# A change to a kernel

A Trainium2 kernel in raw Bass for eight cores. Each change is traced through the code before it is run; then its result is given, and at the end why.

## The inputs

From the reference program:

~~~python
kernel_name = 'mk_macaron_d1_jaxref_1024_a3c2a1'
def setup_inputs(seed: int = 0):
    np.random.seed(seed)
    _w = jnp.asarray
    def _L0_attn_setup():
        import jax, jax.numpy as jnp
        import numpy as np
        import math
        N_HEADS, D_HEAD, D_MODEL = (16, 64, 1024)
        B, S = (4, 2048)
        NEG_MASK = -100000.0
        key = jax.random.key(seed)
        ks = jax.random.split(key, 9)
        bound = math.sqrt(6.0 / (D_MODEL + D_HEAD))
        def w(k):
            return jax.random.uniform(k, (N_HEADS, D_MODEL, D_HEAD), jnp.float32, -bound, bound)
        return {'x': jax.random.normal(ks[0], (B, S, D_MODEL), jnp.float32), 'Q_w': w(ks[1]), 'Q_b': jnp.zeros((N_HEADS, D_HEAD), jnp.float32), 'K_w': w(ks[2]), 'K_b': jnp.zeros((N_HEADS, D_HEAD), jnp.float32), 'V_w': w(ks[3]), 'V_b': jnp.zeros((N_HEADS, D_HEAD), jnp.float32), 'O_w': jax.random.uniform(ks[4], (N_HEADS, D_HEAD, D_MODEL), jnp.float32, -bound, bound), 'O_b': jnp.zeros((D_MODEL,), jnp.float32)}
    _L0_attn_in = _L0_attn_setup()
    def _L0_ffn_setup():
        import jax, jax.numpy as jnp
        import numpy as np
        D_MODEL, D_FF, RANK = (1024, 4096, 256)
        B, S = (4, 4096)
        key = jax.random.key(seed)
        ks = jax.random.split(key, 7)
        return {'x': jax.random.normal(ks[0], (B, S, D_MODEL), dtype=jnp.float32), 'U1': jax.random.normal(ks[1], (D_MODEL, RANK), dtype=jnp.float32) * 0.02, 'V1': jax.random.normal(ks[2], (RANK, D_FF), dtype=jnp.float32) * 0.02, 'b1': jnp.zeros((D_FF,), dtype=jnp.float32), 'U2': jax.random.normal(ks[3], (D_FF, RANK), dtype=jnp.float32) * 0.02, 'V2': jax.random.normal(ks[4], (RANK, D_MODEL), dtype=jnp.float32) * 0.02, 'b2': jnp.zeros((D_MODEL,), dtype=jnp.float32)}
    _L0_ffn_in = _L0_ffn_setup()
    _d = {
        "L0_attn_x": _L0_attn_in["x"],
        "L0_attn_Q_w": _L0_attn_in["Q_w"],
        "L0_attn_Q_b": _L0_attn_in["Q_b"],
        "L0_attn_K_w": _L0_attn_in["K_w"],
        "L0_attn_K_b": _L0_attn_in["K_b"],
        "L0_attn_V_w": _L0_attn_in["V_w"],
        "L0_attn_V_b": _L0_attn_in["V_b"],
        "L0_attn_O_w": _L0_attn_in["O_w"],
        "L0_attn_O_b": _L0_attn_in["O_b"],
        "L0_ffn_U1": _L0_ffn_in["U1"],
        "L0_ffn_V1": _L0_ffn_in["V1"],
        "L0_ffn_b1": _L0_ffn_in["b1"],
        "L0_ffn_U2": _L0_ffn_in["U2"],
        "L0_ffn_V2": _L0_ffn_in["V2"],
        "L0_ffn_b2": _L0_ffn_in["b2"],
    }
    _x0 = _d["L0_attn_x"]
    _d["L0_attn_x"] = jax.random.normal(jax.random.fold_in(jax.random.key(seed), 1), (8, 2048, 1024), dtype=_x0.dtype)
    del _x0
    return _d
~~~

## The kernel

This version passes the check below. Parts that the changes do not touch are left out, as marked.

~~~python
import numpy as np
import ml_dtypes
import concourse.bass as bass
import concourse.mybir as mybir
from concourse.bass_utils import run_bass_kernel_spmd
F32 = mybir.dt.float32
BF16 = mybir.dt.bfloat16
AF = mybir.ActivationFunctionType
OP = mybir.AluOpType
AX = mybir.AxisListType
S = 2048
D = 1024
NM = D // 128
NP = 8
RK = 256
DF = 4096
NF = DF // 128
TC = 512
NCH = S // TC
EPS = 1e-5
KB = 1024
C_B1, C_B2, C_QB, C_KB, C_OB, NCOL = 0, 32, 40, 48, 56, 64
class Queue:
# ... lines 24 to 29 left out
    def need(self, *tokens):
        for t in tokens:
            if t is None:
                continue
            if isinstance(t, list):
                self.need(*t)
                continue
            sem, val = t
            if self.passed.get(id(sem), 0) >= val:
                continue
            self.passed[id(sem)] = val
            self.items.append(lambda e, sem=sem, val=val: e.wait_ge(sem, val))
    def do(self, fn):
        self.n += 1
        self.items.append(lambda e, fn=fn: fn(e).then_inc(self.sem, 1))
        return (self.sem, self.n)
    def run(self, fn):
        self.items.append(fn)
# ... lines 48 to 52 left out
class Landing:
    def __init__(self, nc, name):
        self.sem = nc.alloc_semaphore("d_" + name)
        self.n = 0
    def load(self, q, out, src):
        self.n += 16
        q.items.append(lambda e, out=out, src=src: e.dma_start(out, src).then_inc(self.sem, 16))
        return (self.sem, self.n)
def build_nc(debug=()):
    nc = bass.Bass("TRN2", target_bir_lowering=False, dynamic_dma_scratch_size=2048)
    def dram(name, shape, dt=F32, kind="ExternalInput"):
        return nc.dram_tensor(name, shape, dt, kind=kind).ap()
    d_x = dram("x", [NCH, 128, NM, TC])
    d_u1 = dram("u1", [2, 128, 4, RK])
    d_v1 = dram("v1", [8, 128, 2, 512])
    d_u2 = dram("u2", [8, 128, 4, RK])
    d_v2 = dram("v2", [2, 128, D])
    d_wq = dram("wq", [NP, 128, NM, 128])
    d_wk = dram("wk", [NP, 128, NM, 128])
    d_wv = dram("wv", [NP, 128, NM, 128])
    d_wo = dram("wo", [NM, 128, NP, 128])
    d_cols = dram("cols", [128, NCOL])
# ... lines 75 to 85 stand in the diff
    def region(size):
        o = pos[0]
        pos[0] += size
        assert pos[0] <= 229344, pos[0]
        return o
    def at(name, shape, dt, off):
        return nc.alloc_sbuf_tensor_at(name, [128] + shape, dt, offset=off)
    R_X, R_YB, R_AT = region(64 * KB), region(32 * KB), region(32 * KB)
    R_V, R_QK, R_PT, R_W = region(24 * KB), region(24 * KB), region(8 * KB), region(16 * KB)
    R_SQ, R_RS, R_VAR = region(8 * KB), region(4 * KB), region(4 * KB)
    R_C = region(5 * KB)
    x = at("x", [NCH, NM, TC], F32, R_X)
    yb = at("yb", [NCH, NM, TC], BF16, R_YB)
    attn = at("attn", [NCH, NP, TC], BF16, R_AT)
    sq = at("sq", [NM, TC], BF16, R_SQ)
    rstd = at("rstd", [2, TC], F32, R_RS)
    var = at("var", [2, TC], F32, R_VAR)
# ... lines 103 to 109 stand in the diff
    mask = cbf[:, 2:4, :]
    epsc = small[:, 0:1]
    b2h = small[:, 1:9]
# ... lines 113 to 121 stand in the diff
    def load_x(c, i):
        t_x[c][i] = ld_x[c][i].load(SP, x[:, c, 2 * i:2 * i + 2, :], d_x[c, :, 2 * i:2 * i + 2, :])
    t_eps = POOL.do(lambda e: e.memset(epsc, EPS))
# ... lines 125 to 132 stand in the diff
        return q.do(lambda e: e.tensor_tensor(o, a, a, OP.mult))
    def ln_sum(b, tiles, ready):
        PE.need(bank_free[b])
        t = None
        for m in range(NM):
            PE.need(ready[m // 2])
            f = lambda e, m=m: e.matmul(ps[:, b, :], ones, tiles[:, m, :], start=(m == 0), stop=(m == NM - 1))
            if m < NM - 1:
                PE.run(f)
            else:
                t = PE.do(f)
        return t
    def ln_var(slot, b1, t1, b2, t2, free):
        return ln_var2(slot, b2, t2, ln_var1(slot, b1, t1, free))
    def ln_var1(slot, b1, t1, free):
        ACT.need(t1, free)
        bank_free[b1] = ACT.do(lambda e: e.activation(rstd[:, slot, :], ps[:, b1, :], AF.Square))
        return bank_free[b1]
    def ln_var2(slot, b2, t2, t_sq):
        DVE.need(t_sq, t2)
        bank_free[b2] = DVE.do(lambda e: e.tensor_tensor(var[:, slot, :], ps[:, b2, :], rstd[:, slot, :], OP.subtract))
        return bank_free[b2]
    def ln_rstd(lo, hi, ready):
        ACT.need(ready, t_eps)
        t = ACT.do(lambda e: e.activation(var[:, lo:hi, :], var[:, lo:hi, :], AF.Ln, bias=epsc))
        ACT.need(t)
        return ACT.do(lambda e: e.activation(rstd[:, lo:hi, :], var[:, lo:hi, :], AF.Exp, scale=-0.5))
# ... lines 160 to 172 left out
        t = DVE.do(lambda e: e.tensor_tensor(F["pb"][:, c % 2, m, :], ps[:, b, :], rstd[:, 0, :], OP.mult))
        bank_free[b] = t
# ... lines 175 to 185 left out
        bank_free[b] = None
# ... lines 187 to 195 left out
    def ffn_u2(F, g):
        c, fc = divmod(g, NF)
        PE.need(F["t_gelu"][g], F["t_u2w"][fc // 4])
        t = None
        for m in range(2):
            if fc == 0:
                PE.need(bank_free[3 + m])
            f = lambda e, m=m: e.matmul(ps[:, 3 + m, :], F["u2"][:, fc, 128 * m:128 * (m + 1)],
                                        F["hb"][:, g % 4, :], start=(fc == 0), stop=(fc == NF - 1))
            if m == 0:
                PE.run(f)
# ... lines 207 to 209 left out
        if fc == NF - 1:
            DVE.need(t, F["qm_free"][c % 2])
            t0 = DVE.do(lambda e: e.tensor_scalar(F["qm"][:, c % 2, 0, :], ps[:, 3, :], 0.5, None, OP.mult))
            ACT.need(t, F["qm_free"][c % 2])
            t1 = ACT.do(lambda e: e.activation(F["qm"][:, c % 2, 1, :], ps[:, 4, :], AF.Copy, scale=0.5))
            bank_free[3], bank_free[4] = t0, t1
            F["t_qm"][c] = [t0, t1]
    def ffn_v2(F, c, m, b):
        PE.need(F["t_qm"][c], F["t_v2"], bank_free[b])
        PE.run(lambda e: e.matmul(ps[:, b, :], F["v2"][:, 0, 128 * m:128 * (m + 1)], F["qm"][:, c % 2, 0, :],
                                  start=True, stop=False))
        t = PE.do(lambda e: e.matmul(ps[:, b, :], F["v2"][:, 1, 128 * m:128 * (m + 1)], F["qm"][:, c % 2, 1, :],
# ... lines 222 to 235 stand in the diff
    v2b = at("v2b", [2, D], BF16, R_PT + 4 * KB)
    v1b = at("v1b", [8, 2, 512], BF16, R_AT)
    u2b = at("u2b", [NF, RK], BF16, R_AT + 16 * KB)
    NST = 6
    stg = at("stg", [NST, 1024], F32, R_V)
# ... lines 241 to 246 stand in the diff
    def stage(src):
        i = st_n[0] % NST
        st_n[0] += 1
        SP.need(st_free[i])
        return i, ld_st[i].load(SP, stg[:, i, :], src)
    u1_st = [stage(d_u1[i].rearrange("p c r -> p (c r)")) for i in range(2)]
# ... lines 253 to 259 stand in the diff
        w_in["u2", j] = stage(d_u2[j].rearrange("p c r -> p (c r)"))
    def cast_v1u2(j):
        i, t = w_in["v1", j]
        DVE.need(t)
        st_free[i] = F1["t_v1"][j] = DVE.do(lambda e, i=i: e.tensor_copy(
            v1b[:, j].rearrange("p a f -> p (a f)"), stg[:, i, :]))
        i, t = w_in["u2", j]
        POOL.need(t)
        st_free[i] = F1["t_u2w"][j] = POOL.do(lambda e, i=i: e.tensor_copy(
            u2b[:, 4 * j:4 * j + 4, :].rearrange("p c r -> p (c r)"), stg[:, i, :]))
# ... lines 270 to 283 stand in the diff
        u1_cast.append(DVE.do(lambda e, i=i: e.tensor_copy(
            u1b[:, 4 * i:4 * i + 4, :].rearrange("p c r -> p (c r)"), stg[:, u1_st[i][0], :])))
    PE.need(t_cb)
    for k in range(NM):
        PE.need(u1_cast[k // 4])
        f = lambda e, k=k: e.matmul(ps[:, 0, 0:RK], ones, u1b[:, k, :], start=(k == 0), stop=(k == NM - 1))
        if k < NM - 1:
            PE.run(f)
        else:
            t_cs = PE.do(f)
    ACT.need(t_eps)
    ACT.do(lambda e: e.activation(small[:, 25:26], epsc, AF.Ln))
    xb0 = yb[:, 0]
    cast0 = [ln_cast(0, 0, xb0, t_x[0][0])]
    DVE.need(t_cs)
    F1["t_u1"] = []
    for i in range(2):
        t = DVE.do(lambda e, i=i: e.tensor_tensor(
            u1b[:, 4 * i:4 * i + 4, :], stg[:, u1_st[i][0], :].rearrange("p (c r) -> p c r", c=4),
            ps[:, 0:1, 0:RK].broadcast_to([128, 4, RK]), OP.subtract))
        F1["t_u1"].append(t)
        st_free[u1_st[i][0]] = t
    bank_free[0] = t
    cast0 += [ln_cast(0, i, xb0, t_x[0][i]) for i in range(1, 4)]
    sq0 = [ln_square(ACT, i, xb0, cast0[i], None, sq) for i in range(4)]
    def pair_mm(b, lhs, tiles, i, ready):
        PE.need(ready)
        t = None
        for k in (2 * i, 2 * i + 1):
            f = lambda e, k=k: e.matmul(ps[:, b, :], lhs(k), tiles[:, k, :], start=(k == 0), stop=(k == NM - 1))
            if k < NM - 1:
                PE.run(f)
# ... lines 316 to 319 left out
    for i in range(4):
        t1 = pair_mm(5, lambda k: ones, xb0, i, cast0[i])
        if i == 3:
            t2 = pair_mm(6, lambda k: ones, sq, i, sq0[i])
        for m in range(2):
            tk[m] = pair_mm((7, 3)[m], lambda k, m=m: u1b[:, k, 128 * m:128 * (m + 1)], xb0, i, F1["t_u1"])
        if i < 3:
# ... lines 327 to 332 stand in the diff
    cast_v1u2(0)
    u1_evict(F1, 0, (7, 3), tk, t_r)
    load_v1u2(3)
    for i in range(2):
        load_x(1, i)
# ... lines 338 to 344 stand in the diff
        L.setdefault(("c", c), []).append(t)
        L.setdefault(("s", c), []).append(ln_square(DVE, i, yb[:, c], t, L.get("sq1f"), sq1))
    def ln1_stat(c, b1, b2):
        a = ln_sum(b1, yb[:, c], L["c", c])
# ... lines 349 to 371 stand in the diff
            t_yb[c] = L["y", c]
            L["rstd1_free"] = L["y", c]
    def f1_break(c, banks):
        lo = 0 if c + 1 < NCH else 1
        hi = 2 if c >= 1 else 1
        t = ln_rstd(lo, hi, [L.get(("v", c + 1)), L.get(("v2", c - 1))])
        if c >= 1:
            L["r2", c - 1] = t
        if c + 1 < NCH:
            tk = u1_chunk(F1, c + 1, banks, yb[:, c + 1], None)
            L["u1", c + 1] = tk
            u1_evict(F1, c + 1, banks, tk, t)
    L["u1", 0] = tk
    extra = {}
    def put(c, s, fn, *args):
        extra.setdefault(NF * c + s, []).append(lambda: fn(*args))
    for j in range(1, 8):
        put(0, 4 * j - 3, cast_v1u2, j)
    put(0, 1, load_v1u2, 4)
    put(0, 1, load_x, 1, 2)
    put(0, 5, load_v1u2, 5)
    put(0, 5, load_x, 1, 3)
    put(0, 9, load_v1u2, 6)
    put(0, 13, load_v1u2, 7)
    put(0, 17, load_v2)
    for i in range(4):
        put(0, 18 + i, load_x, 2, i)
        put(1, 5 + i, load_x, 3, i)
    for i, s in enumerate((18, 20, 23, 26)):
# ... lines 401 to 411 stand in the diff
            put(c, 20, ln1_stat, c + 1, 6, 7)
        put(c, 23, f1_break, c, (5, 6))
        for m in range(8):
            put(c, 26 + (3 * m) // 4, ln2_scale, c - 1, m)
    def stream(F, chunks, head=()):
        n = chunks * NF
# ... lines 418 to 423 left out
                u = g - 2
                if u % NF == 1:
                    ffn_u2(F, u - 1)
                if u % NF:
                    ffn_u2(F, u)
        assert not extra, extra.keys()
# ... lines 430 to 438 stand in the diff
    KM = [at(f"KM{i}", [S], BF16, R_QK + 12 * KB * i + 8 * KB) for i in range(2)]
    pt = at("pt", [4, 2, TC], BF16, R_PT)
    wqk = at("wqk", [2, NM, 128], BF16, R_W)
    wvb = at("wvb", [NM, 256], BF16, R_W + 4 * KB)
    wst = at("wst", [2, NM, 128], F32, R_W + 8 * KB)
    nsq_a = at("nsq_a", [4, TC], BF16, R_SQ)
    nsq_b = at("nsq_b", [4, TC], BF16, R_PT)
    LR = [at("LR0", [TC], F32, R_RS + 2 * KB), at("LR1", [TC], F32, R_VAR + 2 * KB)]
    ld_w = [Landing(nc, f"w{i}") for i in range(2)]
    w_stage_free = [None, None]
    t_w = {}
    wq_free = [None, None]
    wv_free = [None]
# ... lines 452 to 460 left out
        ab_n[0] += 1
        return 6 + ab_n[0] % 2
    def side_bank():
        return 6 + (ab_n[0] + 1) % 2
    def w_load(i, src, free=None):
        SP.need(w_stage_free[i], free)
# ... lines 467 to 493 stand in the diff
        PE.need(t_w["qk"[which], p], t_yb[ch], bank_free[b])
        t = None
        for k in range(NM):
            f = lambda e, k=k: e.matmul(ps[:, b, :], wqk[:, which, k, :], yb[:, ch, k, :],
                                        start=(k == 0), stop=(k == NM - 1))
            if k < NM - 1:
                PE.run(f)
                yield 1
            else:
                t = PE.do(f)
        if ch == NCH - 1:
            wq_free[which] = t
        n = nsq_n[0] % 4
        nsq_n[0] += 1
# ... lines 508 to 513 stand in the diff
                r = slice(64 * h, 64 * h + 64)
                toks.append(DVE.do(lambda e, r=r, h=h: e.tensor_scalar(
                    QZ[s][r, h, csl], ps[r, b, :], cols[r, C_QB + p:C_QB + p + 1], None, OP.add)))
        elif q is ACT:
            toks.append(ACT.do(lambda e: e.activation(
                KM[s][:, csl], ps[:, b, :], AF.Identity, bias=cols[:, C_KB + p:C_KB + p + 1])))
        else:
            toks.append(DVE.do(lambda e: e.tensor_scalar(
                KM[s][:, csl], ps[:, b, :], cols[:, C_KB + p:C_KB + p + 1], None, OP.add)))
        bank_free[b] = toks[-1]
        t_QK.setdefault(p, []).extend(toks)
        DVE.need(toks, nsq_free[n])
        if which == 0:
            for h in range(2):
                r = slice(64 * h, 64 * h + 64)
                tn = DVE.do(lambda e, r=r, h=h: e.tensor_tensor(
                    nsq[r, n, :], QZ[s][r, h, csl], QZ[s][r, h, csl], OP.mult))
        else:
            tn = DVE.do(lambda e: e.tensor_tensor(nsq[:, n, :], KM[s][:, csl], KM[s][:, csl], OP.mult))
        L["n", p, which, ch] = (n, tn)
        yield 1
    def norm(p, which, ch):
        n, tn = L["n", p, which, ch]
# ... lines 537 to 544 left out
        bank_free[b] = t
# ... lines 546 to 570 left out
        bank_free[b] = t
        t_nb[p] = t
        yield 1
    def v_proj(gr, kt0):
        b = main_bank()
        PE.need(t_w["v", gr], t_yb[kt0 // 4], bank_free[b])
        for kt in (kt0, kt0 + 1):
            o = 256 * (kt - kt0)
            for k in range(NM):
                f = lambda e, k=k, kt=kt, o=o: e.matmul(
                    ps[:, b, o:o + 256], yb[:, kt // 4, k, 128 * (kt % 4):128 * (kt % 4 + 1)],
                    wvb[:, k, :], start=(k == 0), stop=(k == NM - 1))
                if k < NM - 1:
                    PE.run(f)
                    if k % 2:
                        yield 1
                else:
                    t = PE.do(f)
                    if kt == kt0:
                        yield 1
        DVE.need(t, vslot_free[gr % 2], t_vb[0])
        dst = V[gr % 2][:, kt0:kt0 + 2, :, :].rearrange("p t a (h d) -> p (t a) h d", h=3)[:, :, 0:3:2, :]
        td = DVE.do(lambda e: e.tensor_tensor(
            dst, ps[:, b, :].rearrange("p (a h d) -> p a h d", a=4, h=2),
            vbr[:, :].rearrange("p (a h d) -> p a h d", a=4, h=2), OP.add))
        t_V[gr, kt0] = t_V[gr, kt0 + 1] = td
        bank_free[b] = td
        if kt0 == 14:
            wv_free[0] = t
        yield 1
    def norm_mid(p, main, which):
        u = 0
        for _ in main:
            yield 1
            u += 1
            if u == 4:
                for w, ch in which:
                    yield from norm(p, w, ch)
    def go(gen):
        for _ in gen:
            pass
# ... lines 612 to 630 stand in the diff
        ld_vb.load(SP, vbr[:, 0:256], d_vb[0:1, 256 * gr:256 * (gr + 1)].partition_broadcast(128))
# ... lines 632 to 638 stand in the diff
            r = slice(64 - 64 * h, 128 - 64 * h)
            POOL.need(POOL.drained())
            t_z.append(POOL.do(lambda e, h=h, r=r: e.memset(QZ[i][r, h, :], 0.0)))
        POOL.need(POOL.drained())
    def first_loads():
        w_stage_free[0] = w_stage_free[1] = L["sq1f"]
        for w in range(2):
            wqk_load(0, w)
# ... lines 647 to 663 stand in the diff
    stream(F1, NCH)
    qk_free[1] = t_z[:2]
    POOL.need(F1["t_u2"][127], F1["t_gelu"][127])
    q_zeros(0)
# ... lines 668 to 691 stand in the diff
    L["vbuse", 0] = t_V[0, 15]
    go(bound_out(0))
    qk_free[0] = t_z[2:]
    ORDER = [(0, 0), (1, 0), (0, 1), (1, 1), (2, 0), (2, 1), (3, 0), (3, 1)]
    ORDER7 = [(0, 0), (0, 1), (1, 0), (1, 1), (2, 0), (2, 1), (3, 0), (3, 1)]
    steps = []
    for p in range(NP):
        for it, (c, h) in enumerate(ORDER7 if p == NP - 1 else ORDER):
            n = 2 * c + 2
            for r in range(n):
                steps.append((p, c, h, r, n, 8 * p + it))
    t_s, t_e, t_av = {}, {}, {}
    LR_free = [L["rstd1_free"], L["rstd1_free"]]
# ... lines 705 to 707 left out
    def tile_cols(c, kt):
        return max(0, 128 * (kt - 4 * c))
    def qk_step(i):
        p, c, h, r, n, it = steps[i]
# ... lines 712 to 714 left out
        PE.need(t_e.get(i - 2), t_QK[p])
# ... lines 716 to 718 left out
        for j in range(2):
            kt = 2 * r + j
# ... lines 721 to 731 left out
        t_e[i] = ACT.do(lambda e: e.activation(
            pt[:, i % 4, :, lo:TC], ps[:, 2 * sl:2 * sl + 2, lo:TC], AF.Exp,
            bias=nbias[:, 2 * (p % 2) + h:2 * (p % 2) + h + 1], scale=0.125))
# ... lines 735 to 743 left out
    def av_step(i):
        p, c, h, r, n, it = steps[i]
        gr, pr = p // 2, p % 2
# ... lines 747 to 751 left out
        for j in range(2):
            kt = 2 * r + j
# ... lines 754 to 761 left out
        t_av[i] = t
# ... lines 763 to 772 left out
        def multiply():
            DVE.need(tn, t_sc)
            td = DVE.do(lambda e: e.tensor_tensor(attn[vr, c, p, :], ps[vr, b, :], LR[q][vr, :], OP.mult))
            bank_free[b] = td
            LR_free[q] = td
            t_at[p, c, h] = td
        later.setdefault(i + LAG + 1, []).append(invert)
        later.setdefault(i + LAG + 2, []).append(multiply)
        if i + 1 == len(steps) or steps[i + 1][0] != p:
            if p % 2:
                vslot_free[gr % 2] = [t]
    def window(p):
        gr = p // 2 + 1
        new = p % 2 == 0 and gr < 4
        more = p + 2 < NP
        mains = [(lambda w=w, ch=ch: qk_proj(p + 1, w, ch)) for w in range(2) for ch in range(4)]
        if gr < 4:
            mains += [(lambda kt=kt: v_proj(gr, kt)) for kt in range(8 * (p % 2), 8 * (p % 2) + 8, 2)]
        nm = [(lambda w=w, ch=ch: norm(p + 1, w, ch)) for w in range(2) for ch in range(4)]
        def last_norm():
            yield from nm[7]()
            bound(p + 1)
        side, after = {}, {}
        for n, at_main in enumerate((1, 2, 4, 5, 6, 7, 8) if gr < 4 else (1, 2, 3, 4, 5, 6, 7)):
            side[at_main] = nm[n]
# ... lines 798 to 807 stand in the diff
                    wv_load(gr, j)
            after[-1] = new_v
            after[1] = lambda: [wv_cast(gr, j) for j in range(2)]
        if more:
            after[4] = lambda: wqk_load(p + 2, 0)
# ... lines 813 to 823 stand in the diff
            u = 0
            for _ in mk():
                yield 1
                u += 1
                if u == 4 and n in side:
                    yield from side[n]()
            if n in after:
                after[n]()
        if gr == 4:
            yield 1
            yield from last_norm()
# ... lines 835 to 842 stand in the diff
    wos = at("wos", [3, NP, 128], F32, R_V)
    xb3 = [at("xb3a", [NM, TC], BF16, R_QK + 12 * KB), at("xb3b", [NM, TC], BF16, R_V)]
    u1c = at("u1c", [NM, RK], BF16, R_QK + 20 * KB)
    pb2 = at("pb2", [2, 2, TC], BF16, R_V + 8 * KB)
    v1c = at("v1c", [8, 2, 512], BF16, R_YB)
    u2c = at("u2c", [NF, RK], BF16, R_YB + 16 * KB)
    v2c = at("v2c", [2, D], BF16, R_V + 12 * KB)
# ... lines 850 to 856 stand in the diff
    def wo_load(m):
        SP.need(wos_free[m % 3], vslot_free[0])
        L["wo", m] = ld_wo[m % 3].load(SP, wos[:, m % 3], d_wo[m])
    def wo_cast(m, q):
        q.need(L["wo", m], wq_free, wv_free[0])
        wos_free[m % 3] = t_wo[m] = q.do(lambda e: e.tensor_copy(wo[:, m], wos[:, m % 3]))
    def o_proj(c, m, b=None):
        b = main_bank() if b is None else b
        PE.need(t_wo[m], bank_free[b])
        t = None
        for k in range(NP):
            PE.need([t_at[k, c, h] for h in range(2)])
            f = lambda e, k=k: e.matmul(ps[:, b, :], wo[:, m, k, :], attn[:, c, k, :],
                                        start=(k == 0), stop=(k == NP - 1))
            if k < NP - 1:
                PE.run(f)
                yield 1
# ... lines 874 to 877 left out
        t = DVE.do(lambda e: e.scalar_tensor_tensor(
            x[:, c, m, :], ps[:, b, :], cols[:, C_OB + m:C_OB + m + 1], x[:, c, m, :], OP.add, OP.add))
        bank_free[b] = t
        t_x2[c][m] = t
# ... lines 882 to 899 left out
    def window7():
# ... lines 901 to 906 left out
        b1 = main_bank()
        t1 = ln_sum(b1, xb3[0], L["c3", 0])
        for m in range(NM):
            yield 1
        t1 = ln_var1(0, b1, t1, None)
        for m in range(2, 4):
            yield from o_proj(1, m)
        b2 = main_bank()
# ... lines 915 to 942 left out
    win, acc, want = None, 0, 0
# ... lines 944 to 950 left out
    for i in range(len(steps) + LAG + 3):
        if i < len(steps):
            p, c, h, r, n, it = steps[i]
            k = i - 40 * p
            if k == 0:
                if win is not None:
                    pull(10 ** 6)
                if p == NP - 1:
                    L["ybend"] = wq_free
                    L["qk6"] = qk_free[1]
                    L["xb3f", 0] = qk_free[1]
                    L["xb3f", 1] = wos_free
                win = window(p) if p < NP - 1 else window7()
                acc = 0
            if (p, k) in hooks:
# ... lines 966 to 974 stand in the diff
                want = 0 if k < 9 else (k - 8) * 7.0
        for fn in later.pop(i, []):
            fn()
        tight = False
        if LAG <= i < len(steps) + LAG:
            j = i - LAG
            tight = steps[j][3] == 0 and j > 0 and steps[j - 1][4] == 2 and i < len(steps)
        if tight:
            pull(want)
        if LAG <= i < len(steps) + LAG:
            av_step(i - LAG)
        if i < len(steps) and not tight:
            pull(want)
    pull(10 ** 6)
    ob = [6, 7, 0, 1, 2, 3]
    F2["t_v2"] = None
    SP.need(t_av[len(steps) - 1], t_at[7, 3, 1])
    F2["t_v2"] = ld_sc[3].load(SP, v2c[:, :, :], s_v2)
    F2["qm_free"] = [[t_av[len(steps) - 1]], [t_av[len(steps) - 1]]]
    for b in range(4):
        bank_free[b] = t_e[len(steps) - 1 - (1 if (len(steps) - 1) % 2 != b // 2 else 0)]
    for g in range(-4, 0):
        F2["t_u2"][g] = t_av[len(steps) - 1]
    F2["pb_free"][1] = wos_free
# ... lines 999 to 1004 stand in the diff
        ld_out.load(SP, d_out[c, :, m, :], x[:, c, m, :])
    def f2_stat(c, b1, b2):
        a = ln_sum(b1, xb3[c % 2], L["c3", c])
        b = ln_sum(b2, sq, L["s3", c])
        L["sq3f"] = b
        L["v3", c] = ln_var(0, b1, a, b2, b, F2["rstd0_free"])
    def f2_break(c):
        t = ln_rstd(0, 1, L["v3", c + 1])
        tk = u1_chunk(F2, c + 1, (6, 7), xb3[(c + 1) % 2], None)
        L["xb3f", (c + 1) % 2] = tk
        u1_evict(F2, c + 1, (6, 7), tk, t)
    extra = {}
    for c in range(NCH):
        if c >= 1:
            for m in range(8):
                put(c, 4 + m, out_tile, c - 1, m, (7, 5, 6)[m % 3])
        if c + 1 < NCH:
            if c >= 1:
                for i in range(4):
# ... lines 1024 to 1029 stand in the diff
    SP.need((ld_out.sem, ld_out.n))
    with nc.Block() as blk:
        blk.sync(SP.play)
        blk.tensor(PE.play)
        blk.scalar(ACT.play)
        blk.vector(DVE.play)
        blk.gpsimd(POOL.play)
    return nc
def host_inputs(inputs):
    f = lambda n: np.asarray(inputs["L0_" + n])
    x = f("attn_x")
    def proj(w):
        w = w.transpose(1, 0, 2).reshape(NM, 128, NP, 128)
        return np.ascontiguousarray(w.transpose(2, 1, 0, 3))
    cols = np.zeros((128, NCOL), np.float32)
    for off, v in ((C_B1, f("ffn_b1")), (C_B2, f("ffn_b2")), (C_QB, f("attn_Q_b")), (C_KB, f("attn_K_b")),
                   (C_OB, f("attn_O_b"))):
        v = v.reshape(-1, 128).T
        cols[:, off:off + v.shape[1]] = v
    cbf = np.zeros((128, 4, 128), np.float32)
    cbf[:, 0] = 1.0 / D
    cbf[0:64, 1, 0:64] = 1.0
    cbf[64:128, 1, 64:128] = 1.0
    cbf[:, 2] = cbf[:, 3] = np.triu(np.ones((128, 128), np.float32))
    cf = np.zeros((128, 2, 128), np.float32)
    cf[0, 0, :] = -0.125
    cf[64, 1, :] = -0.125
    c = np.ascontiguousarray
    common = dict(
        u1=c(f("ffn_U1").reshape(2, 4, 128, RK).transpose(0, 2, 1, 3)),
        v1=c(f("ffn_V1").reshape(2, 128, 8, 512).transpose(2, 1, 0, 3)),
        u2=c(f("ffn_U2").reshape(8, 4, 128, RK).transpose(0, 2, 1, 3)),
        v2=c(f("ffn_V2").reshape(2, 128, D)),
# ... lines 1063 to 1069 stand in the diff
    nc = build_nc()
    res = run_bass_kernel_spmd(nc, in_maps, core_ids=list(range(8)))
    out = np.empty((8, S, D), np.float32)
    for b in range(8):
        out[b] = res.results[b]["out"].transpose(0, 3, 2, 1).reshape(S, D)
    return out
~~~

## The check

Each version is built for the chip and then run in the instruction-level simulator with its race detector on. The run must end, and the outputs must be finite and agree with the reference within bounds. A version can fail by a data race, a semaphore race, a deadlock, NaN or inf, wrong values, a read of memory that it has not written, or a refusal by the build. The simulator fills memory that was never written with NaN and refuses most reads of bytes that still belong to an earlier tile.

## Change 1, to the kernel above

~~~diff
--- before.py
+++ after.py
@@ -75,11 +75,13 @@
     d_vb = dram("vb", [1, D])
     d_cb = dram("cbf", [128, 4, 128], BF16)
     d_cf = dram("cf", [128, 2, 128])
+    d_of = dram("of", [128, 128])
     d_out = dram("out", [NCH, 128, NM, TC], kind="ExternalOutput")
     s_v1 = dram("sv1", [128, 8, 2, 512], BF16, "Internal")
     s_u2 = dram("su2", [128, NF, RK], BF16, "Internal")
     s_u1 = dram("su1", [128, NM, RK], BF16, "Internal")
     s_v2 = dram("sv2", [128, 2, D], BF16, "Internal")
+    s_mu = dram("smu", [NCH, TC], F32, "Internal")
     dbg = {n: dram("dbg_" + n, [NCH, 128, NM, TC], kind="ExternalOutput") for n in debug}
     PE, ACT, DVE, POOL, SP = (Queue(nc, n) for n in ("pe", "act", "dve", "pool", "sp"))
     pos = [2176]
@@ -103,7 +105,8 @@
     cbf = at("cb", [4, 128], BF16, R_C)
     sel = at("cfs", [2, 128], F32, R_C + KB)
     cols = at("cols", [NCOL], F32, R_C + 2 * KB)
-    small = at("small", [32], F32, R_C + 2 * KB + 256)
+    small = at("small", [40], F32, R_C + 2 * KB + 256)
+    onef = at("onef", [128], F32, R_C + 2 * KB + 448)
     vbr = at("vbr", [512], F32, R_C + 3 * KB)
     ones = cbf[:, 0, :]
     blk2 = cbf[:, 1, :]
@@ -113,9 +116,12 @@
     nmax = small[:, 9:17]
     ucol = small[:, 17:21]
     nbias = small[:, 21:25]
+    b2c = small[:, 26:34]
+    mb2 = small[:, 34:35]
+    rmc = small[:, 35:37]
     ps = nc.alloc_psum_tensor("ps", [128, 8, 512], F32)
     bank_free = {b: None for b in range(8)}
-    ld_cb, ld_cf, ld_cols, ld_vb = (Landing(nc, n) for n in ("cb", "cf", "cols", "vb"))
+    ld_cb, ld_cf, ld_of, ld_cols, ld_vb = (Landing(nc, n) for n in ("cb", "cf", "of", "cols", "vb"))
     t_cb = ld_cb.load(SP, cbf[:, :, :], d_cb)
     ld_x = [[Landing(nc, f"x{c}{i}") for i in range(4)] for c in range(NCH)]
     t_x = [[None] * 4 for _ in range(NCH)]
@@ -125,8 +131,8 @@
     def ln_cast(c, i, xb, x_ready, free=None, q=DVE):
         q.need(x_ready, free)
         return q.do(lambda e: e.tensor_copy(xb[:, 2 * i:2 * i + 2, :], x[:, c, 2 * i:2 * i + 2, :]))
-    def ln_square(q, i, xb, ready, free, buf):
-        o, a = buf[:, 2 * i:2 * i + 2, :], xb[:, 2 * i:2 * i + 2, :]
+    def ln_square(q, i, src, ready, free, buf):
+        o, a = buf[:, 2 * i:2 * i + 2, :], src[:, 2 * i:2 * i + 2, :]
         q.need(ready, free)
         if q is ACT:
             return q.do(lambda e: e.activation(o, a, AF.Square))
@@ -222,14 +228,14 @@
                                      start=False, stop=True))
         if m == NM - 1:
             F["qm_free"][c % 2] = t
-        DVE.need(t, t_b2h)
+        DVE.need(t, F["t_b2"], F["t_xin"][c, m])
         t = DVE.do(lambda e: e.scalar_tensor_tensor(
-            x[:, c, m, :], ps[:, b, :], b2h[:, m:m + 1], x[:, c, m, :], OP.add, OP.add))
+            x[:, c, m, :], ps[:, b, :], F["b2"][:, m:m + 1], x[:, c, m, :], OP.add, OP.add))
         bank_free[b] = t
         return t
     def new_ffn(**kw):
         F = dict(t_pb={}, t_gelu={}, t_u2={}, t_qm={}, pb_free=[None, None], qm_free=[None, None],
-                 rstd0_free=None)
+                 rstd0_free=None, t_xin={})
         F.update(kw)
         return F
     u1b = at("u1b", [NM, RK], BF16, R_PT)
@@ -241,6 +247,9 @@
     hb = at("hb", [4, TC], BF16, R_QK)
     pb = at("pb", [2, 2, TC], BF16, R_QK + 4 * KB)
     qm = at("qm", [2, 2, TC], BF16, R_QK + 8 * KB)
+    mu = at("mu", [2, TC], F32, R_QK + 20 * KB)
+    v2r = at("v2r", [2, D], BF16, R_W)
+    rmb = at("rmb", [2, 128], BF16, R_V + 23 * KB)
     ld_st = [Landing(nc, f"st{i}") for i in range(NST)]
     st_free = [None] * NST
     st_n = [0]
@@ -253,7 +262,8 @@
     for i in range(4):
         load_x(0, i)
     t_cols = ld_cols.load(SP, cols[:, :], d_cols)
-    F1 = new_ffn(u1=u1b, v1=v1b, u2=u2b, v2=v2b, hb=hb, pb=pb, qm=qm, t_v1=[None] * 8, t_u2w=[None] * 8)
+    t_of = ld_of.load(SP, onef[:, :], d_of)
+    F1 = new_ffn(b2=b2c, u1=u1b, v1=v1b, u2=u2b, v2=v2b, hb=hb, pb=pb, qm=qm, t_v1=[None] * 8, t_u2w=[None] * 8)
     w_in = {}
     def load_v1u2(j):
         w_in["v1", j] = stage(d_v1[j].rearrange("p a f -> p (a f)"))
@@ -270,14 +280,33 @@
     def load_v2():
         for r in range(2):
             w_in["v2", r] = stage(d_v2[r])
-    def cast_v2():
-        F1["t_v2"] = []
+    def center_v2():
+        F1["t_v2"], F1["t_v2r"] = [], []
         for r in range(2):
-            i, t = w_in["v2", r]
+            i, t_ld = w_in["v2", r]
+            POOL.need(t_ld)
+            F1["t_v2r"].append(POOL.do(lambda e, i=i, r=r: e.tensor_copy(v2r[:, r, :], stg[:, i, :])))
+            DVE.need(t_ld)
+            t = DVE.do(lambda e, i=i, r=r: e.tensor_reduce(rmc[:, r:r + 1], stg[:, i, :], AX.X, OP.add))
             DVE.need(t)
-            t = DVE.do(lambda e, i=i, r=r: e.tensor_copy(v2b[:, r, :], stg[:, i, :]))
-            st_free[i] = t
+            t = DVE.do(lambda e, r=r: e.tensor_scalar(rmc[:, r:r + 1], rmc[:, r:r + 1], 1.0 / D, None, OP.mult))
+            DVE.need(t, st_free[5])
+            t = DVE.do(lambda e, i=i, r=r: e.tensor_scalar(
+                v2b[:, r, :], stg[:, i, :], rmc[:, r:r + 1], None, OP.subtract))
             F1["t_v2"].append(t)
+            st_free[i] = [t, F1["t_v2r"][r]]
+            t = DVE.do(lambda e, r=r: e.tensor_copy(rmb[:, r, :], rmc[:, r:r + 1].broadcast_to([128, 128])))
+            F1["t_v2"].append(t)
+    def center_b2():
+        DVE.need(t_b2h)
+        t = DVE.do(lambda e: e.tensor_reduce(small[:, 37:38], b2h, AX.X, OP.add))
+        PE.need(t, t_of, bank_free[6])
+        t = PE.do(lambda e: e.matmul(ps[:, 6, 0:1], onef[:, :], small[:, 37:38], start=True, stop=True))
+        DVE.need(t)
+        t = DVE.do(lambda e: e.tensor_copy(mb2, ps[:, 6, 0:1]))
+        bank_free[6] = t
+        DVE.need(t)
+        F1["t_b2"] = DVE.do(lambda e: e.tensor_scalar(b2c, b2h, mb2, None, OP.subtract))
     u1_cast = []
     for i in range(2):
         DVE.need(u1_st[i][1])
@@ -327,6 +356,14 @@
             pair_mm(6, lambda k: ones, sq, i, sq0[i])
     sq_free = t2
     t_r = ln_rstd(0, 1, ln_var(0, 5, t1, 6, t2, None))
+    t_mu = {}
+    ld_mu = [Landing(nc, f"mu{i}") for i in range(2)]
+    def keep_mean(c, b, tok):
+        DVE.need(tok, L.get(("mud", c - 2)))
+        t_mu[c] = DVE.do(lambda e: e.tensor_copy(mu[:, c % 2, :], ps[:, b, :]))
+        bank_free[b] = [bank_free[b], t_mu[c]]
+    L = {"sqf": sq_free, ("c", 0): cast0}
+    keep_mean(0, 5, t1)
     ACT.do(lambda e: e.activation(small[:, 25:26], epsc, AF.Gelu_apprx_tanh))
     for j in range(3):
         load_v1u2(j)
@@ -338,7 +375,6 @@
     DVE.need(t_cols)
     t_b2h = DVE.do(lambda e: e.tensor_scalar(b2h, cols[:, C_B2:C_B2 + 8], 0.5, None, OP.mult))
     t_yb = [None] * NCH
-    L = {"sqf": sq_free}
     sq1 = at("sq1", [NM, TC], BF16, R_W + 8 * KB)
     def ln1_prep(c, i):
         t = ln_cast(c, i, yb[:, c], t_x[c][i])
@@ -349,23 +385,33 @@
         b = ln_sum(b2, sq1, L["s", c])
         L["sq1f"] = b
         L["v", c] = ln_var(0, b1, a, b2, b, F1["rstd0_free"])
+        keep_mean(c, b1, a)
+    def x_center(c, m):
+        POOL.need(t_mu[c], L["c", c][m // 2])
+        F1["t_xin"][c, m] = POOL.do(lambda e: e.tensor_tensor(
+            x[:, c, m, :], x[:, c, m, :], mu[:, c % 2, :], OP.subtract))
+    def mean_out(c, b):
+        PE.need(F1["t_qm"][c], F1["t_v2"], bank_free[b])
+        PE.run(lambda e: e.matmul(ps[:, b, :], rmb[:, 0, :], qm[:, c % 2, 0, :], start=True, stop=False))
+        t = PE.do(lambda e: e.matmul(ps[:, b, :], rmb[:, 1, :], qm[:, c % 2, 1, :], start=False, stop=True))
+        F1["qm_free"][c % 2] = t
+        DVE.need(t, F1["t_b2"], [F1["t_xin"][c, m] for m in range(NM)])
+        t = DVE.do(lambda e: e.scalar_tensor_tensor(
+            mu[0:1, c % 2, :], ps[0:1, b, :], mb2[0:1, :], mu[0:1, c % 2, :], OP.add, OP.add))
+        bank_free[b] = t
+        SP.need(t)
+        L["mud", c] = ld_mu[c % 2].load(SP, s_mu[c:c + 1, :], mu[0:1, c % 2, :])
     def ln2_tile(c, m, b):
         t = ffn_v2(F1, c, m, b)
         if m % 2:
-            i = m // 2
-            q = POOL if c == NCH - 1 else DVE
-            t = ln_cast(c, i, yb[:, c], t, L.get(("u1", c)), q)
-            L.setdefault(("c2", c), []).append(t)
             q = ACT if c == NCH - 1 else POOL
-            L.setdefault(("s2", c), []).append(ln_square(q, i, yb[:, c], t, L["sqf"], sq))
-    def ln2_stat(c, b1, b2):
-        a = ln_sum(b1, yb[:, c], L["c2", c])
-        b = ln_sum(b2, sq, L["s2", c])
-        L["sqf"] = b
-        L["xbf", c] = a
-        L["v2", c] = ln_var(1, b1, a, b2, b, L.get("rstd1_free"))
+            L.setdefault(("s2", c), []).append(ln_square(q, m // 2, x[:, c], t, L["sqf"], sq))
+    def ln2_stat(c, b):
+        L["sqf"] = t = ln_sum(b, sq, L["s2", c])
+        DVE.need(t, L.get("rstd1_free"))
+        bank_free[b] = L["v2", c] = DVE.do(lambda e: e.tensor_copy(var[:, 1, :], ps[:, b, :]))
     def ln2_scale(c, m, q=DVE):
-        q.need(L["r2", c], L["xbf", c], L["s2", c])
+        q.need(L["r2", c], L["u1", c])
         t = q.do(lambda e: e.tensor_tensor(yb[:, c, m, :], x[:, c, m, :], rstd[:, 1, :], OP.mult))
         L.setdefault(("y", c), []).append(t)
         if m == NM - 1:
@@ -401,11 +447,18 @@
         put(0, s, ln1_prep, 1, i)
     put(0, 28, ln1_stat, 1, 5, 6)
     put(0, 29, f1_break, 0, (7, 5))
-    put(0, 31, cast_v2)
+    put(0, 3, center_b2)
+    put(0, 31, center_v2)
+    for m in range(NM):
+        put(0, 4 + 3 * m, x_center, 0, m)
+        put(1, 14 + m, x_center, 1, m)
+        put(1, 24 + m, x_center, 2, m)
+        put(2, 22 + m, x_center, 3, m)
     for c in range(1, NCH):
         for m in range(8):
             put(c, 3 + (3 * m) // 2, ln2_tile, c - 1, m, (7, 5, 6)[m % 3])
-        put(c, 17, ln2_stat, c - 1, 7, 5)
+        put(c, 15, mean_out, c - 1, 6)
+        put(c, 17, ln2_stat, c - 1, 7)
         if c + 1 < NCH:
             for i in range(4):
                 put(c, 14 + i, ln1_prep, c + 1, i)
@@ -430,9 +483,9 @@
     ld_sc = [Landing(nc, f"sc{i}") for i in range(4)]
     t_sc = []
     def keep_weights():
-        SP.need(F1["t_v1"], F1["t_u2w"], F1["t_u1"], F1["t_v2"])
+        SP.need(F1["t_v1"], F1["t_u2w"], F1["t_u1"], F1["t_v2r"])
         t_sc.extend([ld_sc[0].load(SP, s_v1, v1b[:, :, :, :]), ld_sc[1].load(SP, s_u2, u2b[:, :, :]),
-                     ld_sc[2].load(SP, s_u1, u1b[:, :, :]), ld_sc[3].load(SP, s_v2, v2b[:, :, :])])
+                     ld_sc[2].load(SP, s_u1, u1b[:, :, :]), ld_sc[3].load(SP, s_v2, v2r[:, :, :])])
     put(1, 9, keep_weights)
     V = [at(f"V{i}", [16, 2, 192], BF16, R_V + 12 * KB * i) for i in range(2)]
     QZ = [at(f"QZ{i}", [2, S], BF16, R_QK + 12 * KB * i) for i in range(2)]
@@ -467,27 +520,8 @@
         return ld_w[i].load(SP, wst[:, i], src)
     def w_cast(i, t_ld, dst, free):
         POOL.need(t_ld, free)
-        return POOL.do(lambda e: e.tensor_copy(dst, wst[:, i]))
-    def w_center(pieces):
-        b = side_bank()
-        out = []
-        for n, (i, t_cast, dst) in enumerate(pieces):
-            PE.need(t_cast, bank_free[b])
-            for k in range(NM):
-                f = lambda e, k=k, n=n, dst=dst: e.matmul(ps[:, b, 128 * n:128 * n + 128], ones, dst[:, k, :],
-                                                          start=(k == 0), stop=(k == NM - 1))
-                if k < NM - 1:
-                    PE.run(f)
-                else:
-                    t = PE.do(f)
-        DVE.need(t)
-        for n, (i, t_cast, dst) in enumerate(pieces):
-            t = DVE.do(lambda e, n=n, i=i, dst=dst: e.tensor_tensor(
-                dst, wst[:, i], ps[:, b:b + 1, 128 * n:128 * n + 128].broadcast_to([128, NM, 128]), OP.subtract))
-            w_stage_free[i] = t
-            out.append(t)
-        bank_free[b] = t
-        return out
+        w_stage_free[i] = POOL.do(lambda e: e.tensor_copy(dst, wst[:, i]))
+        return w_stage_free[i]
     def qk_proj(p, which, ch, q=DVE):
         s = (p + 1) % 2
         b = main_bank()
@@ -508,6 +542,8 @@
         nsq = nsq_b if p == 0 else nsq_a
         csl = slice(TC * ch, TC * (ch + 1))
         q.need(t, qk_free[s], t_cols)
+        if p == 0 and which == 1:
+            q.need(L["mud", 2 if ch < 2 else 3])
         toks = []
         if which == 0:
             for h in range(2):
@@ -612,19 +648,12 @@
     def wqk_load(p, which):
         L["wl", p, which] = w_load(which, (d_wq if which == 0 else d_wk)[p])
     def wqk_cast(p, which):
-        L["wc", p, which] = w_cast(which, L["wl", p, which], wqk[:, which], wq_free[which])
-    def wqk_center(p):
-        t_w["q", p], t_w["k", p] = w_center([(w, L["wc", p, w], wqk[:, w]) for w in range(2)])
-        yield 1
-        yield 1
+        t_w["qk"[which], p] = w_cast(which, L["wl", p, which], wqk[:, which], wq_free[which])
     def wv_load(gr, j):
         L["vl", gr, j] = w_load(j, d_wv[2 * gr + j])
     def wv_cast(gr, j):
-        L["vc", gr, j] = w_cast(j, L["vl", gr, j], wvb[:, :, 128 * j:128 * (j + 1)], wv_free[0])
-    def wv_center(gr):
-        t_w["v", gr] = w_center([(j, L["vc", gr, j], wvb[:, :, 128 * j:128 * (j + 1)]) for j in range(2)])
-        yield 1
-        yield 1
+        t_w.setdefault(("v", gr), []).append(
+            w_cast(j, L["vl", gr, j], wvb[:, :, 128 * j:128 * (j + 1)], wv_free[0]))
     t_vb = [None]
     def vb_load(gr):
         SP.need(L.get(("vbuse", gr - 1)))
@@ -632,7 +661,7 @@
         t_vb[0] = ld_vb.load(SP, vbr[:, 256:512], d_vb[0:1, 256 * gr:256 * (gr + 1)].partition_broadcast(128))
     t_one, t_z = [], []
     def v_ones(i):
-        POOL.need(st_free)
+        POOL.need(st_free, L.get(("rmb", i)))
         t_one.append(POOL.do(lambda e: e.memset(V[i][:, :, :, 64:128], 1.0)))
     def q_zeros(i):
         for h in range(2):
@@ -647,17 +676,14 @@
         vb_load(0)
     t_cf = []
     put(1, 20, v_ones, 0)
-    put(2, 18, v_ones, 1)
     put(2, 20, q_zeros, 1)
     put(3, 1, first_loads)
     put(3, 1, lambda: t_cf.append(ld_cf.load(SP, sel[:, :, :], d_cf)))
     for w in range(2):
         put(3, 6 + w, wqk_cast, 0, w)
-    put(3, 14, lambda: go(wqk_center(0)))
     for j in range(2):
-        put(3, 14, wv_load, 0, j)
-        put(3, 20, wv_cast, 0, j)
-    put(3, 22, lambda: go(wv_center(0)))
+        put(3, 10, wv_load, 0, j)
+        put(3, 17, wv_cast, 0, j)
     put(3, 23, lambda: [go(v_proj(0, kt)) for kt in (0, 2)])
     put(3, 24, lambda: [wqk_load(1, w) for w in range(2)])
     vslot_free = [t_one, t_one]
@@ -668,24 +694,29 @@
     go(qk_proj(0, 0, 0))
     for m in range(NM):
         ln2_tile(3, m, (5, 3, 4, 0, 1, 2)[m % 6])
-    for kt in (4, 6, 8):
+    mean_out(3, 5)
+    L["rmb", 1] = F1["qm_free"][1]
+    for kt in (4, 6):
         go(v_proj(0, kt))
-    a = ln_sum(5, yb[:, 3], L["c2", 3])
-    b = ln_sum(3, sq, L["s2", 3])
-    L["xbf", 3] = a
-    L["sqf"] = b
-    L["v2", 3] = ln_var(1, 5, a, 3, b, L.get("rstd1_free"))
-    L["r2", 3] = ln_rstd(1, 2, L["v2", 3])
     go(qk_proj(0, 1, 0, ACT))
+    L["sqf"] = t = ln_sum(3, sq, L["s2", 3])
+    ACT.need(t, t_eps, L["rstd1_free"])
+    bank_free[3] = t = ACT.do(lambda e: e.activation(var[:, 1, :], ps[:, 3, :], AF.Ln, bias=epsc))
+    ACT.need(t)
+    L["r2", 3] = ACT.do(lambda e: e.activation(rstd[:, 1, :], var[:, 1, :], AF.Exp, scale=-0.5))
     go(norm_mid(0, qk_proj(0, 0, 1), [(0, 0)]))
     for m in range(NM):
         ln2_scale(3, m, POOL if m % 2 else DVE)
     go(norm_mid(0, qk_proj(0, 1, 1, ACT), [(1, 0)]))
     go(norm_mid(0, qk_proj(0, 0, 2), [(0, 1)]))
     go(norm_mid(0, qk_proj(0, 1, 2, ACT), [(1, 1)]))
-    go(norm_mid(0, v_proj(0, 10), [(0, 2)]))
+    go(norm_mid(0, v_proj(0, 8), [(0, 2)]))
+    go(v_proj(0, 10))
     go(norm_mid(0, qk_proj(0, 0, 3), [(1, 2)]))
+    wqk_cast(1, 0)
     go(qk_proj(0, 1, 3, ACT))
+    wqk_cast(1, 1)
+    v_ones(1)
     go(norm_mid(0, v_proj(0, 12), [(0, 3)]))
     go(norm_mid(0, v_proj(0, 14), [(1, 3)]))
     bound(0)
@@ -798,10 +829,7 @@
         if gr < 4:
             side[9] = last_norm
             side[10] = lambda: bound_out(p + 1)
-            if more:
-                side[11] = lambda: wqk_center(p + 2)
         if new:
-            side[3] = lambda: wv_center(gr)
             def new_v():
                 vb_load(gr)
                 for j in range(2):
@@ -813,11 +841,6 @@
             after[6] = lambda: wqk_cast(p + 2, 0)
             after[8] = lambda: wqk_load(p + 2, 1)
             after[10] = lambda: wqk_cast(p + 2, 1)
-        if p == 0:
-            for w in range(2):
-                wqk_cast(1, w)
-            yield 0
-            yield from wqk_center(1)
         if -1 in after:
             after[-1]()
         for n, mk in enumerate(mains):
@@ -835,8 +858,6 @@
             yield 1
             yield 1
             yield from bound_out(p + 1)
-            if more:
-                yield from wqk_center(p + 2)
         elif p % 2:
             L["vbuse", gr] = t_V[gr, 15]
     wo = at("wo", [NM, NP, 128], BF16, R_W)
@@ -850,7 +871,7 @@
     qm2 = at("qm2", [2, 2, TC], BF16, R_V + 16 * KB)
     hb2 = at("hb2", [4, TC], BF16, R_PT)
     ld_wo = [Landing(nc, f"wo{i}") for i in range(3)]
-    F2 = new_ffn(u1=u1c, v1=v1c, u2=u2c, v2=v2c, hb=hb2, pb=pb2, qm=qm2)
+    F2 = new_ffn(b2=b2h, t_b2=t_b2h, u1=u1c, v1=v1c, u2=u2c, v2=v2c, hb=hb2, pb=pb2, qm=qm2)
     t_wo = [None] * NM
     t_x2 = [[None] * NM for _ in range(NCH)]
     wos_free = [None] * 3
@@ -966,9 +987,9 @@
                 hooks[p, k]()
             qk_step(i)
             if p == 0:
-                want = (1 if k == 0 else 0 if k < 4 else (k - 3) * 115 / 36)
+                want = 0 if k < 4 else (k - 3) * 108 / 36
             elif p < NP - 2:
-                want = (k + 1) * (96 + 9 + 2 + (2 if p % 2 == 0 else 0)) / 39.5
+                want = (k + 1) * (96 + 9) / 39.5
             elif p == NP - 2:
                 want = (k + 1) * 78 / 39.5
             else:
@@ -999,6 +1020,16 @@
     for m in range(NM):
         go(o_proj(3, m, ob[m % 6]))
     ld_out = Landing(nc, "out")
+    mu2 = at("mu2", [2, TC], F32, R_V + 20 * KB)
+    ld_mu2 = [Landing(nc, f"mu2{i}") for i in range(2)]
+    t_mu2 = {}
+    def mean_load(c):
+        SP.need(L["mud", 2], L["mud", 3], t_av[len(steps) - 1], [F2["t_xin"][c - 2, m] for m in range(NM)] if c >= 2 else None)
+        t_mu2[c] = ld_mu2[c % 2].load(SP, mu2[:, c % 2, :], s_mu[c:c + 1, :].partition_broadcast(128))
+    def mean_in(c, m):
+        POOL.need(t_mu2[c], L["c3", c][m // 2], t_x2[c][m])
+        F2["t_xin"][c, m] = POOL.do(lambda e: e.tensor_tensor(
+            x[:, c, m, :], x[:, c, m, :], mu2[:, c % 2, :], OP.add))
     def out_tile(c, m, b):
         t = ffn_v2(F2, c, m, b)
         SP.need(t)
@@ -1024,6 +1055,9 @@
                     put(c, 8 + 2 * i, ln3_prep, c + 1, i)
             put(c, 18, f2_stat, c + 1, 5, 6)
             put(c, 21, f2_break, c)
+        put(c, 0, mean_load, c)
+        for m in range(8):
+            put(c, 20 + m, mean_in, c, m)
     stream(F2, NCH)
     for m in range(NM):
         out_tile(3, m, (5, 6, 7)[m % 3])
@@ -1063,7 +1097,7 @@
         wq=proj(f("attn_Q_w")), wk=proj(f("attn_K_w")), wv=proj(f("attn_V_w")),
         wo=c(f("attn_O_w").reshape(NP, 128, NM, 128).transpose(2, 1, 0, 3)),
         cols=cols, vb=c(f("attn_V_b").reshape(1, D)),
-        cbf=cbf.astype(ml_dtypes.bfloat16), cf=cf)
+        cbf=cbf.astype(ml_dtypes.bfloat16), cf=cf, of=np.full((128, 128), 1.0 / D, np.float32))
     return [dict(common, x=c(x[b].reshape(NCH, TC, NM, 128).transpose(0, 3, 2, 1))) for b in range(8)]
 def kernel(**inputs):
     in_maps = host_inputs(inputs)
~~~

### Trace

1. Hunks in order.
- New DRAM `of`, `smu`. `small` grows to 40 floats. `onef` is added at R_C+2 KB+448, with columns `b2c`, `mb2`, `rmc`.
- `ln_square` takes any source. `ffn_v2` waits on `F["t_b2"]` and `F["t_xin"]`.
- New buffers: `mu` (R_QK+20 KB, 4 KB), `v2r` (R_W, 4 KB), `rmb` (R_V+23 KB, 512 B).
- `center_v2` and `center_b2` replace `cast_v2`. `keep_mean`, `x_center` and `mean_out` are added.
- `ln2_stat` uses one bank, and `ln2_scale` waits on `L["u1", c]`.
- `keep_weights` stores `v2r`.
- Weight centering is removed, and `w_cast` frees the stage.
- `v_ones(1)` moves to the tail. The windows are rescheduled.
- `mu2` (R_V+20 KB), `mean_load` and `mean_in` are added in the second FFN. The host supplies `of`=1/D.

2. Space in R_C: `small` covers offsets 256 to 416 past 2 KB, and `onef` covers 448 to 960, below `vbr` at 1024. Columns 26:34, 34, 35:37 and 37 are disjoint, and the scratch column is 25. No overlap.

3. Arithmetic. x becomes x−mu; the FFN adds centred V2 and centred b2, so x has token mean near zero. The mean of squares is then the variance, and Q/K/V need no centred weights. The removed mean is mu + rowmean(V2)·qm + mean(b2h). `qm` already carries 0.5, and so does `b2h`. `onef`·rowsum gives sum/1024. The second FFN keeps the full LN with uncentred `v2r`, is invariant to a per-token constant, and gets the mean back from `s_mu`. The rounding left in mu cancels, because the same mu is added back.

4. Does `rmb` hit staging? `stg` slot 5 spans 20 to 24 KB of R_V. Stage numbers: u1 0–1, v1/u2 2–17, v2 18–19, so slot 5 is last used by number 17, u2[7]. `cast_v1u2(7)` is put at step 25 and `center_v2` at 31. `DVE.need(t, st_free[5])` stands before the `rmb` write. Closed.

5. `V[1]` spans 12 to 24 KB and covers `rmb`. `v_ones(1)` waits `L["rmb", 1]`, the PE token of `mean_out(3)`, the last reader. `vslot_free` holds the same list `t_one`, so window 0's first V[1] write waits on both memsets. Closed.

6. `mu` and `KM[1]` share R_QK+20 to 24 KB. Pair 0 writes KM[1]. Chunks 0 and 1 are bytes 0–2 KB, which is mu slot 0 (last c=2); chunks 2 and 3 are slot 1 (c=3). The wait is `L["mud", 2 if ch < 2 else 3]`, a DMA completion that follows DVE, which follows all `t_xin`. `mean_out(3)` is traced before the first `qk_proj(0, 1, ...)`. Closed.

7. mu slot reuse: `keep_mean(2)` at (1,20) needs mud 0 from (1,15); `keep_mean(3)` at (2,20) needs mud 1 from (2,15). Both exist. Could ACT and DVE read bank b1 together, a PSUM collision? The DVE subtract, queued earlier, waits the ACT Square token, so the copy starts after the Square is done. The bank's free list keeps both. Closed.

8. `x_center` timing: chunk 0 at steps 4 to 25, consumed from (1,3); chunk 1 at (1,14–21); chunk 2 at (1,24–31) after its stat at 20; chunk 3 at (2,22–29). Each waits on the bf16 cast `L["c", c][m // 2]`. For c=0 that is `cast0`, now in L. No missing key.

9. `ln2_scale` now writes `yb` over the xb that LN1 read. The `L["u1", c]` matmuls follow the ln sums on PE, which waited on the squares; matmuls complete in program order. Closed. `x` is read by the squares; `r2` follows their sum, so later x writes follow too.

10. `var[:, 1]` rewrite: waits `rstd1_free`, the y tokens, which waited the preceding Exp. In the tail ACT waits the same and then its own Ln token. LR0/LR1 reuse waits on y of chunk 3. Closed.

11. Banks: step 15 uses bank 6, step 17 bank 7, step 20 banks 6 and 7; each goes through `bank_free`. `center_b2` uses bank 6 at step 3 with its wait, fp32 both sides, one column. `qm_free` is overwritten by the later PE token.

12. Weight stages: `wqk_cast(0)` at 6–7, `wv_load` at 10, `wv_cast` at 17, `wqk_load(1)` at 24, each waiting the POOL cast. `wqk_cast(1,0)` follows `qk_proj(0,0,3)`, which sets `wq_free[0]`; `wqk_cast(1,1)` follows the K one. In windows, casts at 6 and 10 follow mains 3 and 7. `wv_cast(gr)` waits `wv_free`, set at kt 14. V blocks 0,2,4,6,8,10,12,14 are all covered.

13. `v2r` against `wqk`, both at R_W. POOL writes `v2r` at (0,31). SP stores it at (1,9) on `ld_sc[3]`. `wqk_cast(0, w)` overwrites it at (3,6) with `POOL.need(t_ld, free)` and `wq_free` None. No printed wait on `t_sc` lies between. Is the read still open? `t_ld` is the completion of an SP load issued later on the same queue, also 128 partitions, so both use 16 engines. The Trainium skill's DMA page says that within one queue of one engine, a completed later descriptor guarantees that an earlier one has finished reading, though not writing. The hazard here is exactly an earlier read, so the bytes are safe on the chip. Whether the detector grants this order is not shown. The same question for `nsq_b` over stored `u1b` turns on left-out lines. This stays a risk.

14. `mu2`: wos ends at 12 KB, v2c is 12–16, qm2 16–20, so 20–24 KB held only V[1]. `mean_load` waits the last `t_av` and both mud tokens; c≥2 also waits `mean_in(c-2)`. `mean_in(c)` at steps 20–27 waits the casts and `t_x2`; `out_tile` waits it through `t_xin`. `ln3_prep` is left out; its squares are not judged.

15. Deadlock: every token waited on comes from an instruction traced earlier, so no cycle forms. The SBUF operands of POOL are legal, and no POOL operand is in PSUM.

16. Weighing: arithmetic, banks and reuse close. The riskiest new access is the POOL write of `wqk` over `v2r`, ordered only through the later SP load's completion in `t_ld` and the read guarantee. If the detector rejects that order, the failure would be a data race. A pass is somewhat likelier.

Verdict before the run: it passes the check (chance of passing: 62 in 100).

### Result

The version passed the check. It also gave the right result on a Trainium2 chip.

## Why change 1 passed

A near version failed with a semaphore race:

~~~text
SemaphoreRace: Activation (I-5837) waits for semaphore $132 d_mu >= 48, which can be met by SP (I-174) (incremented it to 48) and also by SP (I-180) (incremented it to 64): on hardware the wait may pass after either.
~~~

From that version to this one:

~~~diff
--- before.py
+++ after.py
@@ -358,5 +358,5 @@
     t_r = ln_rstd(0, 1, ln_var(0, 5, t1, 6, t2, None))
     t_mu = {}
-    ld_mu = Landing(nc, "mu")
+    ld_mu = [Landing(nc, f"mu{i}") for i in range(2)]
     def keep_mean(c, b, tok):
         DVE.need(tok, L.get(("mud", c - 2)))
@@ -401,5 +401,5 @@
         bank_free[b] = t
         SP.need(t)
-        L["mud", c] = ld_mu.load(SP, s_mu[c:c + 1, :], mu[0:1, c % 2, :])
+        L["mud", c] = ld_mu[c % 2].load(SP, s_mu[c:c + 1, :], mu[0:1, c % 2, :])
     def ln2_tile(c, m, b):
         t = ffn_v2(F1, c, m, b)
@@ -1025,5 +1025,5 @@
     t_mu2 = {}
     def mean_load(c):
-        SP.need(L["mud", 3], t_av[len(steps) - 1], [F2["t_xin"][c - 2, m] for m in range(NM)] if c >= 2 else None)
+        SP.need(L["mud", 2], L["mud", 3], t_av[len(steps) - 1], [F2["t_xin"][c - 2, m] for m in range(NM)] if c >= 2 else None)
         t_mu2[c] = ld_mu2[c % 2].load(SP, mu2[:, c % 2, :], s_mu[c:c + 1, :].partition_broadcast(128))
     def mean_in(c, m):
~~~

The stores to `s_mu` read `mu` bytes that are written again later: by `keep_mean` two chunks on, and by pair 0's K evictions, because `KM[1]` covers `mu`. Those K evictions wait on `L["mud", 2 if ch < 2 else 3]`. The near version counted all four stores on one semaphore: 16, 32, 48, 64. The count 48 is the token `L["mud", 2]`, which ACT first needs in `qk_proj(0, 1, 0, ACT)`, and the SP instructions that reach 48 and 64 are the third and fourth stores, those of chunks 2 and 3. Both are queued before that eviction, and nothing makes the second wait for the first, so either could satisfy the wait; that is the message's rule. The Trainium skill's DMA page gives the chip side: engine completions of a later DMA can fill an earlier one's count.

`ld_mu[c % 2].load` keeps the pair apart. Semaphore 0 receives only chunks 0 and 2 (16, 32), semaphore 1 chunks 1 and 3. Within a slot, `DVE.need(tok, L.get(("mud", c - 2)))` holds `keep_mean`; `mean_out` follows it through `x_center`, and `SP.need(t)` holds the next store, so the first has completed. Since a count of chunk 3 no longer includes chunk 2's increment, `mean_load` names both `L["mud", 2]` and `L["mud", 3]`.

The trace in hindsight. Steps 6, 7 and 14 trace the needed waits on slot reuse and both store tokens, but no step asks whether one semaphore could be met by two stores, the fault that the near version had. The pass therefore rests partly on an untested point. Step 14 is false in "20–24 KB held only V[1]": `stg` slot 5 (20 to 24 KB) and `rmb` (from 23 KB) lay there earlier, as step 4 itself counts; both were finished by then. Step 13's doubt over `wqk` on `v2r` is settled for the detector, which reported nothing; the clean chip run does not prove the order there. Its `nsq_b` question and step 14's `ln3_prep` rest on left-out lines.

To carry over. When a change adds DMAs that several engines wait on, list each semaphore's increments and check that each later DMA on it is ordered after the wait or after the increments that the wait counts; when splitting a semaphore, give each former total wait one token per part.
